# A change to a kernel

A Trainium2 kernel in Tile. Each change is traced through the code before it is run; then its result is given, and at the end why.

## The inputs

From the reference program:

~~~python
kernel_name = 'mk_decoder_postln_d4_seqx_r8_1b4884'
~~~

The reference program's inputs, by name, type and shape:

~~~text
x: float32 [128, 64, 128]
ctx_1024: float32 [128, 64, 128]
mask_BxS2_ik0: int32 [128, 64]
mask_Bx1xSxS2_bk0: bool [128, 1, 64, 64]
L0_attn_gate_w: float32 [128, 8]
L0_attn_gate_b: float32 [8]
L0_attn_w1: float32 [8, 128, 512]
L0_attn_b1: float32 [8, 512]
L0_attn_w2: float32 [8, 512, 128]
L0_attn_b2: float32 [8, 128]
L0_xattn_Wq: float32 [128, 128]
L0_xattn_bq: float32 [128]
L0_xattn_Wk: float32 [128, 128]
L0_xattn_bk: float32 [128]
L0_xattn_Wv: float32 [128, 128]
L0_xattn_bv: float32 [128]
L0_ffn_W1: float32 [512, 128]
L0_ffn_b1: float32 [512]
L0_ffn_W2: float32 [128, 512]
L0_ffn_b2: float32 [128]
L1_attn_Wq: float32 [128, 128]
L1_attn_Wk: float32 [128, 128]
L1_attn_Wv: float32 [128, 128]
L1_attn_Wo: float32 [128, 128]
L1_attn_lambda_q1: float32 [8]
L1_attn_lambda_k1: float32 [8]
L1_attn_lambda_q2: float32 [8]
L1_attn_lambda_k2: float32 [8]
L1_xattn_W_q: float32 [128, 128]
L1_xattn_W_k: float32 [128, 128]
L1_xattn_W_v: float32 [128, 128]
L1_xattn_b_v: float32 [128]
L1_xattn_W_o: float32 [128, 128]
L1_xattn_b_o: float32 [128]
L1_ffn_router_w: float32 [32, 128]
L1_ffn_router_b: float32 [32]
L1_ffn_weights1: float32 [32, 128, 32]
L1_ffn_bias1: float32 [32, 32]
L1_ffn_weights2: float32 [32, 32, 128]
L1_ffn_bias2: float32 [32, 128]
L2_attn_Wq: float32 [128, 128]
L2_attn_Wk: float32 [64, 128]
L2_attn_Wv: float32 [64, 128]
L2_attn_Wo: float32 [128, 128]
L2_attn_bo: float32 [128]
L2_xattn_q_w: float32 [128, 128]
L2_xattn_q_b: float32 [128]
L2_xattn_k_w: float32 [128, 128]
L2_xattn_k_b: float32 [128]
L2_xattn_v_w: float32 [128, 128]
L2_xattn_v_b: float32 [128]
L2_ffn_dw_kernel: float32 [128, 1, 3]
L2_ffn_dw_bias: float32 [128]
L2_ffn_pw_w: float32 [128, 128]
L2_ffn_pw_b: float32 [128]
L2_ffn_router_w: float32 [8, 128]
L2_ffn_router_b: float32 [8]
L2_ffn_expert_w: float32 [8, 128, 128]
L2_ffn_expert_b: float32 [8, 128]
L2_ffn_out_w: float32 [128, 128]
L2_ffn_out_b: float32 [128]
L2_ffn_norm_w: float32 [128]
L2_ffn_ff_down_w: float32 [32, 128]
L2_ffn_ff_down_b: float32 [32]
L2_ffn_ff_up_w: float32 [128, 32]
L2_ffn_ff_up_b: float32 [128]
L3_attn_W_qkva: float32 [384, 128]
L3_attn_gamma: float32 [128]
L3_xattn_Wq: float32 [128, 128]
L3_xattn_bq: float32 [128]
L3_xattn_Wk: float32 [128, 128]
L3_xattn_bk: float32 [128]
L3_xattn_Wv: float32 [128, 128]
L3_xattn_bv: float32 [128]
L3_xattn_Wo: float32 [128, 128]
L3_xattn_bo: float32 [128]
L3_ffn_wg: float32 [128, 8]
L3_ffn_W1: float32 [8, 128, 512]
L3_ffn_b1: float32 [8, 512]
L3_ffn_W2: float32 [8, 512, 128]
L3_ffn_b2: float32 [8, 128]
~~~

## The kernel

This version passes the check below. Parts that the changes do not touch are left out, as marked.

~~~python
import math
from contextlib import ExitStack
import numpy as np
import concourse.bass as bass
import concourse.tile as tile
from concourse import mybir
from concourse.masks import make_identity
from concourse._compat import with_exitstack
F32 = mybir.dt.float32
F16 = mybir.dt.float16
BF16 = mybir.dt.bfloat16
I32 = mybir.dt.int32
# ... lines 13 to 18 left out
P = 128
B, S, D = 128, 64, 128
NTOK = B * S
TPC = 4
CT = TPC * P
BPC = CT // S
NC = NTOK // CT
H, HD = 16, 8
FF, FK = 512, 4
# ... lines 28 to 32 left out
GT = 256
NG = 2 * NTOK // GT + E8 - 1
# ... lines 35 to 42 left out
SPACES = {
    "big": (8 * 512, 3), "qx": (8 * CT // 2, 3), "vx": (BPC * 8 * 34 + 32, 2), "e": (1024, 2),
    "wts": (11 * P, 2), "tab": (1024, 2), "qk": (2 * CT, 2), "w": (BPC * (S + 2), 11), "t": (256, 4),
# ... lines 46 to 50 left out
LAYER_WEIGHTS = ["l0x", "l0f", "l1a", "l1x", "l1f", "l2a", "l2x", "l2f", "l3a", "l3x"]
# ... lines 52 to 55 left out
def _rope_tables():
# ... lines 57 to 62 left out
    sc = (sv[None, :] ** power[:, None]).astype(f32)
    sc = np.concatenate([sc, sc], axis=-1)
    c, s = np.cos(freqs), np.sin(freqs)
    rows = [np.tile(t.T, (H, 1))[_PERM] for t in (c * sc, s * sc, c * (1.0 / sc), s * (1.0 / sc))]
    return np.stack(rows, 1).astype(f32)
def _constants():
# ... lines 69 to 73 left out
    vm2 = (par[:, None] == np.arange(2)[None]).astype(f32)
# ... lines 75 to 77 left out
    group = np.broadcast_to(np.arange(NG), (P, NG)).astype(f32)
    ids = np.arange(NTOK // P)[None, :, None] * P + p[:, None, None] + NTOK * np.arange(2)
    out["small"] = np.concatenate([vm2, rev8, rev32, iota8, group, p[:, None], ids.transpose(0, 2, 1).reshape(P, -1)], 1).astype(f32)
# ... lines 81 to 87 left out
    out["alibi"] = alibi.reshape(S, 16, CT).astype(f16)
    n, i = np.arange(8)[:, None, None], np.arange(2)[None, None, :]
    shift = np.broadcast_to(((i == np.arange(16)[:, None, None, None] // 8) & (n == np.arange(16)[:, None, None, None] % 8))[..., None], (16, 8, 2, 2, 256))
    out["shift"] = (SHIFT_K * shift.reshape(16, 16, CT)).astype(f16)
    out["padq"] = np.full((1, 8 * CT), KEEP_Q, f16)
# ... lines 93 to 106 left out
for _n, _w in (("vm2", 2), ("rev8", 8), ("rev32", 32), ("iota8", 8), ("group", NG), ("part", 1), ("ids", 2 * NTOK // P)):
# ... lines 108 to 123 left out
_WEIGHTS = {
# ... lines 125 to 130 left out
    "l0x": lambda i: [_square(i["L0_xattn_Wq"])],
# ... lines 132 to 135 left out
    "l2a": lambda i: _heads(
        [i["L2_attn_Wq"].T] + [np.repeat(i[f"L2_attn_W{n}"].reshape(8, HD, D), 2, axis=0).reshape(P, D).T for n in "kv"] + [i["L2_attn_Wo"].T]
# ... lines 138 to 148 left out
_NBLOCKS = {"l0x": 1, "l0f": 8, "l1a": 6, "l1x": 2, "l1f": 8, "l2a": 4, "l2x": 1, "l2f": 11, "l3a": 3, "l3x": 2}
_COLS = [
    ("l0xbq", 1, lambda i: i["L0_xattn_bq"][:, None]),
# ... lines 152 to 171 left out
_ROWS = [
    ("l0xbv", lambda i: i["L0_xattn_bv"]),
    ("l0fb2", lambda i: i["L0_ffn_b2"]),
# ... lines 175 to 188 left out
    at, o = {}, 0
    for n, w in names_widths:
        at[n] = (o, o + w)
# ... lines 192 to 212 left out
def tile_decoder(ctx: ExitStack, tc: tile.TileContext, a, out):
    nc = tc.nc
    const = ctx.enter_context(tc.tile_pool(name="const", bufs=1))
    space = ctx.enter_context(tc.tile_pool(name="space", bufs=2))
    sm = ctx.enter_context(tc.tile_pool(name="sm", bufs=2))
    psA = ctx.enter_context(tc.tile_pool(name="psA", bufs=2, space=PSUM))
    psB = ctx.enter_context(tc.tile_pool(name="psB", bufs=4, space=PSUM))
    dram = ctx.enter_context(tc.tile_pool(name="dram", bufs=1, space=DRAM))
    mm = nc.tensor.matmul
    V, A, G = nc.vector, nc.scalar, nc.gpsimd
# ... lines 223 to 229 left out
    def work(tag, shape=(P, 512), name=None, dt=F32):
        tag, name = tag if tag in SPACES else OWN.get(tag, "w"), name or tag
        width, bufs = SPACES[tag]
        t = space.tile([P, width], F32, tag=tag, name=name, bufs=bufs)
        n = math.prod(shape[1:])
        t = t if dt == F32 else t.bitcast(dt)
        t = t[: shape[0], :n]
        if len(shape) > 2:
            ax = "abc"[: len(shape) - 1]
            t = t.rearrange(f"p ({' '.join(ax)}) -> p {' '.join(ax)}", **dict(zip(ax[1:], shape[2:])))
        return t
    X = [const.tile([P, TPC, D], F32, tag=f"x{c}", name=f"x{c}") for c in range(NC)]
    for c in range(NC):
        nc.sync.dma_start(out=X[c], in_=x_in[c])
# ... lines 244 to 258 left out
    def col(n):
        return cols[:, _COL_AT[n][0] : _COL_AT[n][1]]
    def row(n):
        return rows[:, _ROW_AT[n][0] : _ROW_AT[n][1]]
    def sc(n):
        return small[:, _SMALL[n][0] : _SMALL[n][1]]
# ... lines 265 to 268 left out
    def bank(name):
        return psB.tile([P, 512], F32, tag="m", name=name)
    def transposed(src, name, bias=None, scale=None, pad=False):
        ps = bank(f"{name}_ps")
        for t in range(TPC):
            nc.tensor.transpose(ps[:, t * P : (t + 1) * P], src[:, t, :], ident)
        dst = work(name)
        if bias is not None:
            A.activation(dst, ps, AF.Identity, bias=bias)
        elif scale is not None:
            A.activation(dst, ps, AF.Identity, scale=scale)
        else:
            A.copy(dst, ps)
        return dst
# ... lines 283 to 292 left out
    def layernorm(c, r, store=False):
        st = sm.tile([P, TPC, 6], F32, tag="lnst", name="lnst")
        mv = sm.tile([P, TPC, 2], F32, tag="lnmv", name="lnmv")
        for t in range(TPC):
            V.bn_stats(st[:, t, :], r[:, t, :])
        for t in range(TPC):
            V.bn_aggr(mv[:, t, :], st[:, t, :])
# ... lines 300 to 303 left out
        G.tensor_tensor(X[c], r, y[:, :, None].to_broadcast([P, TPC, D]), ALU.mult)
        if store:
            nc.sync.dma_start(out=out_v[c], in_=X[c])
    def with_bias(c, name):
        xb = work("xb", (P, TPC, D))
        G.tensor_tensor(xb, X[c], row(name)[:, None, :].to_broadcast([P, TPC, D]), ALU.add)
        return xb
    def add_norm(c, y, base=None):
        r = work("r", (P, TPC, D))
        V.tensor_tensor(r, y.rearrange("p (t d) -> p t d", t=TPC), X[c] if base is None else base, ALU.add)
        layernorm(c, r)
    def pipelined(items, first, second, before=None):
        st = {}
        last = len(items) - 1
        def slot(n):
            if n == 0 and before:
                before()
            if n <= last:
                st[n] = first(items[n])
            if n:
                second(items[n - 1], st.pop(n - 1))
        return [lambda n=n: slot(n) for n in range(last + 2)]
    def staged(items, *stages):
        def slot(n):
            parts = [stages[k](items[n - k]) for k in range(len(stages)) if 0 <= n - k < len(items)]
            while parts:
                parts = [p for p in parts if next(p, parts) is not parts]
        return [lambda n=n: slot(n) for n in range(len(items) + len(stages) - 1)]
    def spread(items, stage, every):
        active = []
        def slot(n):
            if n % every == 0:
                active.append(stage(items[n // every]))
# ... lines 337 to 342 left out
    def first_of(l, n, revn, shape, name, s=None, oh=None):
        m = sm.tile([*shape, 1], F32, tag=f"fo_m{shape[1]}_{n}", name=f"{name}_m")
        full = [*shape, n]
        V.tensor_reduce(m[:, :, 0], l, AX.X, ALU.max)
# ... lines 347 to 350 left out
        V.tensor_tensor(s, s, sc(revn)[:, None, :].to_broadcast(full), ALU.mult)
        k = sm.tile([*shape, 1], F32, tag=f"fo_k{shape[1]}_{n}", name=f"{name}_k")
        V.tensor_reduce(k[:, :, 0], s, AX.X, ALU.max)
        V.tensor_tensor(oh, s, k.to_broadcast(full), ALU.is_equal)
        return oh, m
    def logits(srcT, w, n, bias, name):
        ps = bank(f"{name}_ps")
# ... lines 358 to 361 left out
        V.tensor_tensor(l, v, bias[:, None, :].to_broadcast([P, TPC, n]), ALU.add)
        return l
    def top2(l, name):
# ... lines 365 to 371 left out
        A.activation(d, d, AF.Tanh, scale=0.5)
# ... lines 373 to 389 left out
    k0_dram = dram.tile([NC, P, CT], F32, tag="k0_dram", name="k0_dram")
    k_dram = dram.tile([NC, 3, 2, P, CT], F16, tag="k_dram", name="k_dram")
# ... lines 392 to 394 left out
    def context(c):
# ... lines 396 to 398 left out
        k = bank("k_ps")
        mm(k, w_ctx[:, 0, :], cT, start=True, stop=True)
        k0 = work("k0")
        A.activation(k0, k, AF.Identity, bias=col("l0xbk"))
        nc.sync.dma_start(out=k0_dram[c], in_=k0)
        t = work("qx", (P, 6, CT), "kk", F16)
        for n, bias in enumerate((None, "l2xbk", "l3xbk")):
            k = bank("k_ps")
            mm(k, w_ctx[:, 1 + n, :], cT, start=True, stop=True)
            split(t[:, 2 * n : 2 * n + 2], 1, k, bias and col(bias))
        nc.sync.dma_start(out=k_dram[c].rearrange("n s p t -> p (n s) t"), in_=t)
        vo = work("vx", (P, TPC, 4 * D), "vo")
        for t in range(TPC):
            v = bank("v_ps")
            mm(v, cT[:, t * P : (t + 1) * P], w_ctx[:, 4:8, :].rearrange("p n d -> p (n d)"), start=True, stop=True)
            (A.copy if t % 2 else V.tensor_copy)(vo[:, t, :], v)
        dst = v_dram[c * CT : (c + 1) * CT].rearrange("(t p) n d -> p t (n d)", p=P)
        nc.sync.dma_start(out=dst, in_=vo)
    NT = NTOK // P
    def tmp(name, shape=(P, NT), dt=F32):
        return sm.tile(list(shape), dt, tag=f"nt_{name}", name=f"nt_{name}", bufs=1)
    def moe_top2():
        buf = dram.tile([NG * GT, XW], F32, tag="moe_x", name="moe_x")
        yt = dram.tile([2 * NTOK, D], F32, tag="moe_y", name="moe_y")
        rows_p = NG * GT // P
# ... lines 424 to 431 left out
        def gate(c, xT):
            ps = bank("lg_ps")
            for t in range(TPC):
                mm(ps[:, t * E8 : (t + 1) * E8], xT[:, t * P : (t + 1) * P], col("gatew"), start=True, stop=True)
            v = ps[:, : TPC * E8].rearrange("p (t e) -> p t e", t=TPC)
            V.tensor_tensor(lg[:, c * TPC : (c + 1) * TPC, :], v, row("gateb")[:, None, :].to_broadcast([P, TPC, E8]), ALU.add)
        for f in pipelined(range(NC), lambda c: transposed(X[c], "xT"), gate):
# ... lines 439 to 442 left out
        wt = tmp("wt", (P, 2, NT))
        d = tmp("d")
        V.tensor_tensor(d, m1[:, :, 0], m2[:, :, 0], ALU.subtract)
        A.activation(wt[:, 0], d, AF.Sigmoid)
        A.activation(wt[:, 1], d, AF.Sigmoid, scale=-1.0)
# ... lines 448 to 450 left out
        inn, tot = bank("in_ps"), bank("tot_ps")
        mm(inn, sq[:, 1, :], ohf, start=True, stop=True)
        mm(tot, sq[:, 2, :], ohf, start=True, stop=True)
        ahead, one = work("ahead", full), tmp("one")
# ... lines 455 to 459 left out
        cnt, last, gi = tmp("cnt", (P, E8)), tmp("last", (P, E8)), tmp("gi", (P, E8), I32)
# ... lines 461 to 469 left out
        slot, si = tmp("slot"), tmp("si", (P, 2, NT), I32)
        for n, o in enumerate((o1, o2)):
            V.tensor_tensor(o, o, ahead, ALU.mult)
            V.tensor_reduce(slot, o, AX.X, ALU.add)
            V.tensor_copy(si[:, n], slot)
        of = tmp("of", (P, NG))
        wi = tmp("wi", (P, NG), dt=I32)
        le = work("big", (P, NG, E8), "le")
        V.tensor_tensor(le, last[:, None, :].to_broadcast([P, NG, E8]), sc("group")[:, :, None].to_broadcast([P, NG, E8]), ALU.is_le)
        V.tensor_reduce(of, le, AX.X, ALU.add)
        V.tensor_scalar(of, of, float(E8 - 1), float(P), ALU.min, ALU.mult)
        V.tensor_scalar(wi, of, sc("part"), None, ALU.add)
        ids = sc("ids").rearrange("p (n t) -> p n t", n=2)
        def send(c):
            for n in range(2):
                x = work(f"send{n}", (P, TPC, XW))
                V.tensor_copy(x[:, :, :D], X[c])
                V.tensor_copy(x[:, :, D], ids[:, n, c * TPC : (c + 1) * TPC])
                for t in range(TPC):
                    k = c * TPC + t
                    scatter(buf, si[:, n, k : k + 1], x[:, t, :], NG * GT, "moe_x")
# ... lines 491 to 502 left out
        def hidden(g):
            x, w = XG.pop(g), W_[g]
            to = sm.tile([P, GT // P], I32, tag="moe_to", name="moe_to", bufs=3)
            V.tensor_copy(to, x[:, :, D])
            ps = bank("xT_ps")
            for j in range(GT // P):
                nc.tensor.transpose(ps[:, j * P : (j + 1) * P], x[:, j, :D], ident)
            xT = work("xT", (P, GT))
            V.tensor_copy(xT, ps[:, :GT])
            hT = work("e", (P, FK, GT), "hT")
            ps = psA.tile([P, FK, GT], F32, tag="s", name="h_ps")
            for k in range(FK):
                mm(ps[:, k, :], w[:, k * P : (k + 1) * P], xT, start=True, stop=True)
            b = FF + FK * D
            for k in range(FK):
                A.activation(hT[:, k, :], ps[:, k, :], AF.Gelu_apprx_tanh, bias=w[:, b + k : b + k + 1])
            return hT, to
        def output(g, state):
            (hT, to), w = state, W_.pop(g)
            y = bank("y")
            for j in range(GT // P):
                for k in range(FK):
                    mm(y[:, j * P : (j + 1) * P], hT[:, k, j * P : (j + 1) * P], w[:, FF + k * D : FF + (k + 1) * D], start=(k == 0), stop=(k == FK - 1))
            yo = work("yo", (P, GT // P, D))
            b2 = w[:, None, EW - D :].to_broadcast([P, GT // P, D])
            V.tensor_tensor(yo, y[:, :GT].rearrange("p (j d) -> p j d", d=D), b2, ALU.add)
            for j in range(GT // P):
                scatter(yt, to[:, j : j + 1], yo[:, j, :], 2 * NTOK, "moe_y")
        def first(g):
            if g == 0:
                for n in range(4):
                    weights(n)
                begin(0)
                begin(1)
            if g + 4 < NG:
                weights(g + 4)
            if g + 2 < NG:
                begin(g + 2)
            return hidden(g)
        def combine(c):
# ... lines 543 to 564 stand in the diff
        t = work(name)
        if bias is None:
            A.copy(t, ps)
        else:
            A.activation(t, ps, AF.Identity, bias=bias)
        return t
# ... lines 571 to 611 stand in the diff
                    mm(
                        y[j * S : (j + 1) * S, f * 256 : (f + 1) * 256],
                        pT[:, f, j * S : (j + 1) * S],
# ... lines 615 to 625 stand in the diff
        for n in range(2):
            src = w[:, 4 * n : 4 * n + 4, :].rearrange("p k m -> p (k m)")
            t = work("tmp", (P, 512), "absw")
            s = sm.tile([P, 1], F32, tag="terns", name="terns")
            A.activation(t, src, AF.Abs)
            V.tensor_reduce(s, t, AX.X, ALU.add)
            ps = bank("tern_ps")
            mm(ps[:, 0:1], sq[:, 2, :], s, start=True, stop=True)
            V.tensor_scalar(s, ps[:, 0:1], 1.0 / (D * FF), 1e-8, ALU.mult, ALU.max)
            V.reciprocal(s, s)
            df = wt[:, n].rearrange("p k m -> p (k m)")
            V.tensor_scalar(df, src, s, None, ALU.mult)
            V.tensor_scalar(df, df, -1.0, 1.0, ALU.max, ALU.min)
            V.tensor_scalar(df, df, 12582912.0, None, ALU.add)
# ... lines 640 to 648 stand in the diff
                for j in range(2):
# ... lines 650 to 664 stand in the diff
    pad_dram = dram.tile([1, NTOK], F16, tag="pad_dram", name="pad_dram")
    def query_tiles():
        for i in range(NBUF):
            q = work("qx", (P, 8, CT), f"QX{i}", F16)
            G.memset(q.bitcast(F32), 0.0)
            QX.append(q)
    def key_tiles():
        KX[:] = [None] * NBUF
    def key_tile(b):
        if KX[b] is None:
            KX[b] = work("big", (P, 16, 2, CT // 2), f"KX{b}", F16)
            V.memset(KX[b].bitcast(F32), 0.0)
            nc.sync.dma_start(out=KX[b][SHIFT:].rearrange("p g i t -> p (g i t)"), in_=a["c_shift"])
    def set_eye(b, which):
        nc.sync.dma_start(out=QX[b][BIAS : BIAS + S], in_=a["c_eye"][which][:, None, :].to_broadcast([S, 8, CT]))
    def set_bias(b, src):
        dst = KX[b][BIAS : BIAS + S].rearrange("p g i t -> p (g i) t")
        if src is None:
            V.memset(KX[b][BIAS : BIAS + S].bitcast(F32), 0.0)
        else:
            nc.sync.dma_start(out=dst, in_=src)
    def value_tiles(diff):
        w = VW[diff]
        tiles = []
        for i in range(2):
            v = work("vx", (P, BPC * 8 * w + 32), f"VX{i}")
            G.memset(v, 0.0)
            vv = v[:, : BPC * 8 * w].rearrange("p (n w) -> p n w", w=w)
            for j in range(2):
                G.memset(vv[j * S : (j + 1) * S, :, w - 2 + j : w - 1 + j], 1.0)
            tiles.append(v)
        return tiles
    def split(t, n, ps, bias=None):
# ... lines 698 to 701 left out
        if bias is None:
            A.copy(hi, ps)
            V.tensor_tensor(lo, ps, hi, ALU.subtract)
        else:
            A.activation(hi, ps, AF.Identity, bias=bias)
            for l, p, h in [(lo[:, g], ps[:, g], hi[:, g]) for g in range(2)] if n else [(lo, ps, hi)]:
                V.scalar_tensor_tensor(l, p, bias, h, ALU.add, ALU.subtract)
    def mha(source, project, wv, finish, diff=False, table=None, before=None, cross=None):
        scale = 1.0 / math.sqrt(HD)
# ... lines 711 to 714 left out
        chunks_done[0] += NC
# ... lines 716 to 719 left out
        def pack(c):
# ... lines 721 to 723 left out
            t = work("qk", (P, parts, CT), "qkhl", F16)
            project(c, src[c], [t[:, n : n + 2] for n in range(0, parts, 2)])
# ... lines 726 to 728 left out
            kv = ks.rearrange("s (r n) t -> (s r) n t", n=8)
            nc.sync.dma_start(out=QX[b][PARTS : PARTS + 32], in_=qv)
            nc.sync.dma_start(out=QX[b][PARTS + 32 : PARTS + 48], in_=qv[0:16])
            for part, at in ((0, 0), (1, 0), (2, 16)):
                for i in range(2):
                    r = PARTS + 16 * part + 8 * i
                    nc.sync.dma_start(
                        out=KX[b][r : r + 8, :, i, :],
                        in_=kv[at + 8 * i : at + 8 * i + 8].rearrange("r n (g t) -> r (n g) t", g=2),
# ... lines 738 to 740 left out
        def values(c):
            if not VX:
                VX.extend(value_tiles(diff))
            x = src.pop(c)[-1]
            vv = VX[c % 2][:, : BPC * 8 * w].rearrange("p (s n w) -> p s n w", s=BPC, n=8)
            if cross is not None:
                t = work("vt", (P, BPC, S))
                for i in range(2):
                    h = slice(i * S, (i + 1) * S)
                    rows_c = v_dram[c * CT : (c + 1) * CT, cross, :].rearrange("(s k) (i d) -> i k s d", s=BPC, i=2)
                    nc.sync.dma_start(out=t[h], in_=rows_c[i])
                for i in range(2):
                    h = slice(i * S, (i + 1) * S)
                    (G.tensor_copy if i else A.copy)(vv[h, :, :, i * dh : (i + 1) * dh], t[h].rearrange("p s (n d) -> p s n d", n=8))
                return
            per = 4 if diff else 8
            for f in range(BPC // per):
                ps = bank("v_ps")
                for s in range(per):
                    for i in range(2):
                        rhs = wv if diff else wv[:, i * S : (i + 1) * S]
                        n = rhs.shape[-1]
                        mm(ps[i * S : (i + 1) * S, s * n : (s + 1) * n], x[:, (per * f + s) * S : (per * f + s + 1) * S], rhs, start=True, stop=True)
                for i in range(2):
                    h = slice(i * S, (i + 1) * S)
                    A.copy(vv[h, per * f : per * f + per, :, i * dh : (i + 1) * dh], ps[h].rearrange("p (s n d) -> p s n d", s=per, n=8))
# ... lines 767 to 770 left out
        def largest(c, t):
# ... lines 772 to 778 left out
            V.tensor_reduce(mx[c][:, t % 2].rearrange("p n i -> p (n i)"), s.rearrange("p n (i k) -> p (n i) k", i=2), AX.X, ALU.max)
        def shift(c, u):
            b = buf(c)
            mh = sm.tile([P, 2, 2, 8], F16, tag="mh", name="mh")
            V.tensor_scalar(mh.rearrange("p t i n -> p t n i"), mx.pop(c), -1.0 / SHIFT_K, None, ALU.mult)
# ... lines 784 to 789 left out
        def weights(c, t):
# ... lines 791 to 796 left out
            A.activation(es[c, t], s, AF.Exp, scale=scale)
        def weighted(c, t):
            e, vv = es.pop((c, t)), VX[c % 2]
# ... lines 800 to 802 left out
            if diff:
                av = bank("av_ps")[:, : 8 * w].rearrange("p (n w) -> p n w", n=8)
# ... lines 805 to 811 left out
            if t % 2 == 0:
                avs[c, t // 2] = bank("av_ps").rearrange("p (g q) -> p g q", g=2)
# ... lines 814 to 817 left out
        def heads(c, u):
            if diff:
                for t in (2 * u, 2 * u + 1):
                    av, r = avs.pop((c, t)), rcs[c][:, t]
# ... lines 822 to 828 left out
            A.copy(av, avs.pop((c, u)))
            ps = bank("o_ps")
# ... lines 831 to 842 left out
        def finishing(c, k):
            if k == 0:
                fin[c] = finish(c, os.pop(c))
# ... lines 846 to 848 left out
        def at(g, f, *args):
            plan.setdefault(g, []).append((f, args))
        nlam = []
        if diff:
            at(-7, lambda: nlam.append(lam_neg()))
        if before:
            at(-7, before)
        for c in range(NC):
# ... lines 857 to 859 left out
            at(g, values, c)
# ... lines 861 to 876 left out
    def out_projected(c, o, wo, bv=None, base=None):
        oT = transposed(o, "oT", bias=bv)
        base = with_bias(c, base) if base else None
        yield
        y = bank("y")
# ... lines 882 to 885 left out
    def lam_neg():
# ... lines 887 to 890 left out
        V.tensor_reduce(s, t, AX.X, ALU.add)
        A.activation(s, s, AF.Exp)
        n = const.tile([P, 1], F32, tag="nlam", name="nlam")
        V.tensor_tensor(n, s[:, 1:2], s[:, 0:1], ALU.subtract)
        V.tensor_scalar(n, n, -LAMBDA_INIT, None, ALU.add)
        return n
    def attn_diff():
        w = W[3]
        ps = bank("rot_ps")
        rot = work("tab", (P, 2, P), "wrot")
        for n in range(2):
            mm(ps[:, n * P : (n + 1) * P], w[:, 4 + n, :], sq[:, 0, :], start=True, stop=True)
        V.tensor_copy(rot, ps[:, : 2 * P].rearrange("p (n m) -> p n m", n=2))
        def project(c, src, t):
            full = [P, BPC, S]
            for n in range(2):
                d = []
                for k, wk in enumerate((w[:, n, :], rot[:, n, :])):
                    ps = bank("rope_ps")
                    mm(ps, wk, src[0], start=True, stop=True)
                    d.append(work("rope", full))
                    V.tensor_tensor(d[k], ps.rearrange("p (b s) -> p b s", b=BPC), rope[:, 2 * n + k, None, :].to_broadcast(full), ALU.mult)
                G.tensor_tensor(d[0], d[0], d[1], ALU.add)
                split(t[n], n, d[0].rearrange("p b s -> p (b s)"))
        def finish(c, o):
            s = work("tmp", (P, TPC, D), "sq")
            V.tensor_tensor(s, o, o, ALU.mult)
            ms = sm.tile([P, TPC * 8], F32, tag="ms32", name="ms32")
            V.tensor_reduce(ms, s.rearrange("p t (h d) -> p (t h) d", h=8), AX.X, ALU.add)
            V.tensor_scalar(ms, ms, 1.0 / 16, 1e-5, ALU.mult, ALU.add)
            yield
            y = rsqrt(ms, TPC * 8, "rms")
            V.tensor_scalar(y, y, 1.0 - LAMBDA_INIT, None, ALU.mult)
            ov = o.rearrange("p t (h d) -> p (t h) d", h=8)
            V.tensor_tensor(ov, ov, y[:, :, None].to_broadcast([P, TPC * 8, 16]), ALU.mult)
# ... lines 926 to 931 stand in the diff
        return [transposed(X[c], "xT")]
    def projections(w, bq=None, queries=None):
        def project(c, src, t):
            for n, tn in enumerate(t):
                ps = bank("qk"[n] + "_ps")
                mm(ps, w[:, n, :], src[0], start=True, stop=True)
                b = col(bq) if bq else None
                if queries:
                    ps = queries(c, ps)
                split(tn, n, ps, b)
        return project
    def xattn_causal():
        w = W[4]
        def table(c, b):
            if c < NBUF:
                set_eye(b, 0)
                set_bias(b, a["c_causal"][:, None, :].to_broadcast([S, 32, CT // 2]))
        return mha(
            self_source, projections(w), None,
            lambda c, o: out_projected(c, o, w[:, 1, :], bv=col("l1xbv"), base="l1xbo"),
            table=table, cross=1,
        )
    def attn_alibi():
        w = W[6]
        key_tiles()
        def table(c, b):
            if c < NBUF:
                set_eye(b, 1)
                set_bias(b, a["c_alibi"].rearrange("q g (i t) -> q (g i) t", i=2))
        return mha(
            self_source, projections(w), w[:, 2, :],
            lambda c, o: out_projected(c, o, w[:, 3, :], base="l2abo"),
            table=table,
        )
    def xattn_padded():
# ... lines 967 to 970 left out
        ps = psB.tile([P, 1024], F16, tag="m", name="padT_ps")
# ... lines 972 to 975 left out
        def table(c, b):
# ... lines 977 to 979 left out
            for g in range(2):
                src = pad_dram[:, (2 * c + g) * CT // 2 : (2 * c + g + 1) * CT // 2]
                dst = KX[b][BIAS : BIAS + 1].rearrange("p (n g) i t -> p n g (i t)", g=2)[:, :, g]
                for i in range(2):
                    nc.sync.dma_start(out=dst[:, :, i * 256 : i * 256 + 256], in_=src[:, None, :].to_broadcast([1, 8, CT // 2]))
        def finish(c, o):
            r = work("r", (P, TPC, D))
            G.tensor_tensor(r, o, with_bias(c, "l2xbv"), ALU.add)
# ... lines 988 to 990 left out
    def xattn_masked():
# ... lines 992 to 999 left out
        def queries(c, ps):
            live = sm.tile([S, BPC], F16, tag="live", name="live")
            V.tensor_reduce(live, ms[c], AX.X, ALU.max)
            lp = bank("live_ps")
# ... lines 1004 to 1008 left out
            V.scalar_tensor_tensor(q, ps, col("l3xbq"), lv, ALU.add, ALU.mult)
            return q
        def table(c, b):
# ... lines 1012 to 1014 left out
            V.tensor_scalar(f.rearrange("q g (k s) -> q g s k", s=4), ms.pop(c).rearrange("q (g s) k -> q g s k", g=2), 0.0, KEEP_K, ALU.is_equal, ALU.mult)
            for g in range(2):
                dst = KX[b][BIAS : BIAS + S].rearrange("p (n g) i t -> p n g (i t)", g=2)[:, :, g]
                for i in range(2):
                    nc.sync.dma_start(out=dst[:, :, i * 256 : i * 256 + 256], in_=f[:, g, None, :].to_broadcast([S, 8, CT // 2]))
        return mha(
            source, projections(w, queries=queries), None,
            lambda c, o: out_projected(c, o, w[:, 1, :], bv=col("l3xbv"), base="l3xbo"),
            table=table, cross=3,
        )
    def ffn_routed():
# ... lines 1026 to 1032 left out
        b32 = work("tmp", (P, D), "b32")
# ... lines 1034 to 1036 left out
        part = work("tmp", (P, D), "b2_part", BF16)
# ... lines 1038 to 1047 left out
        st = {}
        def route(c):
            xT = transposed(X[c], "xT")
            yield
            l = logits(xT, col("l1fr"), E32, row("l1frb"), "lg32")
# ... lines 1053 to 1060 left out
            o16 = work("qk", (P, 2, CT), "ohT", BF16)
            A.copy(o16[:, 0], ps[:, :CT])
            G.tensor_scalar(o16[:, 1], o16[:, 0], -1.0, None, ALU.add)
            st[c] = [xT, o16]
            yield
        def hidden(c):
            xT, o16 = st[c]
            h = work("h", (P, 2 * FK, CT), "hT8")
            for k in range(0, 8, 2):
                ps = psA.tile([P, 2, 512], F32, tag="s", name="h_ps")
                for j in range(2):
                    mm(ps[:, j, :], sel[:, k + j, :], o16[:, 1], start=True, stop=False)
                    mm(ps[:, j, :], w[:, k + j, :], xT, start=False, stop=True)
                for j in range(2):
                    A.activation(h[:, k + j, :], ps[:, j, :], AF.Relu, bias=col("l1fb1")[:, k + j : k + j + 1])
                yield
            st[c] = [o16, h]
        def output(c):
            o16, h = st.pop(c)
            y = bank("y")
            for t in range(TPC):
                q = slice(t * P, (t + 1) * P)
                mm(y[:, q], o16[:, 0, q], b2, start=True, stop=False)
                for k in range(8):
                    mm(y[:, q], h[:, k, q], w2[:, k, :], start=False, stop=(k == 7))
                yield
            r = work("r", (P, TPC, D))
            rf = r.rearrange("p t d -> p (t d)")
            V.scalar_tensor_tensor(rf, y, 0.0, X[c].rearrange("p t d -> p (t d)"), ALU.max, ALU.add)
            layernorm(c, r)
            yield
        return staged(range(NC), route, hidden, output)
    def ffn_conv():
# ... lines 1094 to 1105 left out
        st, pair = {}, [None]
        def by_tokens(t):
            return t.rearrange("p (t d) -> p t d", t=TPC)
        def convolve(c):
            if c % 2 == 0:
                pair[0] = work("big", (P, 2, 3, CT), "l2f")
            own = [pair[0][:, c % 2, k, :] for k in range(3)]
            ps = bank("xT_ps")
            for t in range(TPC):
                nc.tensor.transpose(ps[:, t * P : (t + 1) * P], X[c][:, t, :], ident)
            xp = work("kT", (P, BPC, S + 2), "xp")
# ... lines 1117 to 1119 left out
            xc = work("qT", (P, BPC, S), "xc")
            A.activation(xc, xp[:, :, 0:S], AF.Identity, bias=col("dwb"), scale=col("dw")[:, 0:1])
            for k in (1, 2):
                V.scalar_tensor_tensor(xc, xp[:, :, k : k + S], col("dw")[:, k : k + 1], xc, ALU.mult, ALU.add)
            yield
            ps = bank("pw_ps")
            mm(ps, w[:, 0, :], xc.rearrange("p b s -> p (b s)"), start=True, stop=True)
            A.activation(own[2], ps, AF.Silu, bias=col("pwb"))
# ... lines 1128 to 1130 left out
            G.tensor_tensor(by_tokens(own[1]), X[c], row("outb")[:, None, :].to_broadcast([P, TPC, D]), ALU.add)
            st[c] = own
            yield
        def route(c):
            own = st[c]
            ps = bank("pwT_ps")
# ... lines 1137 to 1140 left out
            l = logits(own[0], col("l2fr"), E8, row("l2frb"), "lg")
            yield
            own.append(top2(l, "t2"))
            yield
        def experts(c):
            x1T, _, comb, rw = st[c]
# ... lines 1147 to 1164 left out
        def combine(c):
            _, acc, comb, _ = st[c]
            cT = transposed(by_tokens(comb), "combT")
            yield
            z = bank("z")
            for t in range(TPC):
                q = slice(t * P, (t + 1) * P)
                mm(z[:, q], cT[:, q], w[:, 9, :], start=True, stop=True)
            V.tensor_tensor(acc, acc, z, ALU.add)
            s = work("tmp", name="sq")
            A.activation(s, acc, AF.Square)
            yield
            ms = sm.tile([P, TPC], F32, tag="ms4", name="ms4")
            V.tensor_reduce(ms, by_tokens(s), AX.X, ALU.add)
            V.tensor_scalar(ms, ms, 1.0 / D, 1e-6, ALU.mult, ALU.add)
            y = rsqrt(ms, TPC, "rms")
            yield
            for t in range(TPC):
                h = by_tokens(acc)[:, t, :]
                V.scalar_tensor_tensor(h, h, y[:, t : t + 1], row("normw"), ALU.mult, ALU.mult)
            yield
        def end(c):
            h = by_tokens(st.pop(c)[1])
            hT = transposed(h, "oT")
            base = with_bias(c, "upb")
            G.tensor_tensor(base, base, h, ALU.add)
            yield
            ps = bank("dn_ps")
            mm(ps[:32, :], col("downw"), hT, start=True, stop=True)
            g = work("tmp", (32, 512), "g32")
            A.activation(g, ps[:32, :], AF.Gelu, bias=col("downb")[:32])
            yield
            u = bank("u")
# ... lines 1198 to 1202 left out
        return staged(range(NC), convolve, route, experts, combine, end)
    def attn_scan():
        w = W[9]
        st = {}
        def normed(c):
            s = work("tmp", (P, TPC, D), "sq")
            ss = sm.tile([P, TPC], F32, tag="ms4", name="ms4")
            for t in range(TPC):
                A.activation(s[:, t, :], X[c][:, t, :], AF.Square, accum_out=ss[:, t : t + 1])
# ... lines 1212 to 1216 left out
            st[c] = work("o", (P, TPC, D), "xn")
            G.tensor_tensor(st[c], X[c], y[:, :, None].to_broadcast([P, TPC, D]), ALU.mult)
            yield
        def project(c):
            xT = transposed(st.pop(c), "xT", scale=col("gamma"))
            yield
            q = bank("q_ps")
            mm(q, w[:, 0, :], xT, start=True, stop=True)
            ps = psA.tile([P, 2, 512], F32, tag="s", name="kva_ps")
            for k in range(2):
                mm(ps[:, 1 - k, :], w[:, 2 - k, :], xT, start=True, stop=True)
            yield
            g = work("qT", name="gate")
            A.activation(g, ps[:, 1, :], AF.Sigmoid)
            G.memset(g.rearrange("p (b s) -> p b s", b=BPC)[:, :, 0:1], 0.0)
            h = st[c] = work("kT", name="scan")
            V.tensor_tensor_scan(h, g, ps[:, 0, :], 0.0, ALU.mult, ALU.add)
            V.tensor_tensor(h, h, q, ALU.mult)
            yield
        def end(c):
            h = st.pop(c)
            y = bank("y")
# ... lines 1239 to 1243 left out
        return staged(range(NC), normed, project, end)
# ... lines 1245 to 1255 left out
    def ffn_switch():
        taken = {}
        def route(c):
# ... lines 1259 to 1261 left out
            xT = transposed(X[c], "xT")
            ps = bank("lg_ps")
            for t in range(TPC):
                mm(ps[:, t * E8 : (t + 1) * E8], xT[:, t * P : (t + 1) * P], col("wg"), start=True, stop=True)
# ... lines 1266 to 1272 left out
            ps = bank("in_ps")
# ... lines 1274 to 1279 left out
            if c:
                V.tensor_copy(n[:, 0], taken.pop(c - 1)[:, TPC])
# ... lines 1282 to 1289 left out
            V.tensor_reduce(rank, ahead, AX.X, ALU.add)
            V.tensor_tensor(ahead, oh, sc("iota8")[:, None, :].to_broadcast(full), ALU.mult)
            V.tensor_reduce(slot, ahead, AX.X, ALU.add)
# ... lines 1293 to 1297 left out
            V.tensor_reduce(cw, l, AX.X, ALU.add)
            V.reciprocal(cw, cw)
            V.tensor_copy(x[:, :, D], sc("ids")[:, c * TPC : (c + 1) * TPC])
            A.copy(x[:, :, :D], X[c])
# ... lines 1302 to 1304 left out
            layernorm(c, X[c], store=True)
# ... lines 1306 to 1308 left out
        w, st = {}, {}
        def load(eg):
# ... lines 1311 to 1315 left out
            x = st[eg] = work("eb", (RP, n, SW))
            nc.sync.dma_start(out=x, in_=buf[e * RCAP : (e + 1) * RCAP, :].rearrange("(p i) d -> p i d", p=RP)[:, i0 : i0 + n, :])
            yield
        def hidden(eg):
            e, g = eg
            x, n = st[eg], GROUPS[g][1]
            ps = bank("ebT_ps")
            for i in range(n):
                nc.tensor.transpose(ps[:, i * RP : (i + 1) * RP], x[:, i, :D], ident[:RP, :RP])
            xT = work("xT")
            V.tensor_copy(xT[:, : n * RP], ps[:, : n * RP])
            yield
            hT = work("vx", (P, FK, 512), "hT")
            for k in range(0, FK, 2):
                ps = psA.tile([P, 2, 512], F32, tag="s", name="h_ps")
                for j in range(2):
                    mm(ps[:, j, : n * RP], w[e][:, (k + j) * P : (k + j + 1) * P], xT[:, : n * RP], start=True, stop=True)
                for j in range(2):
                    b = FF + FK * D + k + j
                    A.activation(hT[:, k + j, : n * RP], ps[:, j, : n * RP], AF.Gelu, bias=w[e][:, b : b + 1])
                yield
            st[eg] = (x, hT)
        def output(eg):
            e, g = eg
            x, hT = st.pop(eg)
            n = GROUPS[g][1]
            y = bank("y")
            for i in range(n):
                for k in range(FK):
                    mm(y[:RP, i * P : (i + 1) * P], hT[:, k, i * RP : (i + 1) * RP], w[e][:, FF + k * D : FF + (k + 1) * D], start=(k == 0), stop=(k == FK - 1))
                if i % 2:
                    yield
            r = work("r", (RP, n, D))
            V.tensor_tensor(r, y[:RP, : n * P].rearrange("p (i d) -> p i d", i=n), w[e][:RP, None, EW - D :].to_broadcast([RP, n, D]), ALU.add)
            for i in range(n):
                V.scalar_tensor_tensor(r[:, i, :], r[:, i, :], x[:, i, D + 1 : D + 2], x[:, i, :D], ALU.mult, ALU.add)
            yield
            s = sm.tile([P, TPC, 6], F32, tag="lnst", name="lnst")[:RP, :n]
            mv = sm.tile([P, TPC, 2], F32, tag="lnmv", name="lnmv")[:RP, :n]
            for i in range(n):
                V.bn_stats(s[:, i, :], r[:, i, :])
            for i in range(n):
                V.bn_aggr(mv[:, i, :], s[:, i, :])
            v = sm.tile([P, TPC], F32, tag="lnv", name="lnv")
            if n < TPC:
                V.memset(v, 1.0)
            V.tensor_scalar(v[:RP, :n], mv[:, :, 1], LN_EPS, None, ALU.add)
            yv = rsqrt(v, TPC, "ln", RP)[:RP, :n]
            nm = sm.tile([P, TPC], F32, tag="sw_nm", name="sw_nm")[:RP, :n]
            V.scalar_tensor_tensor(nm, mv[:, :, 0], -1.0, yv, ALU.mult, ALU.mult)
            to = sm.tile([P, TPC], I32, tag="sw_to", name="sw_to")[:RP, :n]
            V.tensor_copy(to, x[:, :, D])
            yield
            for i in range(n):
                A.activation(r[:, i, :], r[:, i, :], AF.Identity, scale=yv[:, i : i + 1], bias=nm[:, i : i + 1])
                scatter(out, to[:, i : i + 1], r[:, i, :], NTOK, "out")
# ... lines 1372 to 1378 stand in the diff
    for n, (step, lead) in enumerate(steps):
        while playing and len(playing[-1]) > lead:
            playing = [p for p in playing if p]
            for p in playing:
# ... lines 1383 to 1389 stand in the diff
        playing = [p for p in playing if p]
        for p in playing:
            p.pop(0)()
def kernel(**inputs):
    import concourse.bacc as bacc
    from concourse.bass_utils import run_bass_kernel_spmd as run
    nc = bacc.Bacc("TRN2", target_bir_lowering=False, num_devices=1)
    arrays = {f"in_{n}_dram": v for n, v in _laid_out(inputs).items()}
    aps = {
        n[3:-5]: nc.dram_tensor(n, v.shape, mybir.dt.from_np(v.dtype), kind="ExternalInput").ap() for n, v in arrays.items()
    }
    out = nc.dram_tensor("out_0_dram", (NTOK, D), F32, kind="ExternalOutput").ap()
    with tile.TileContext(nc, schedule_with_timeline_sim=True) as tc:
        tile_decoder(tc, aps, out)
    r = run(nc, [arrays], core_ids=[0])
    return r.results[0]["out_0_dram"].reshape(B, S, D)
~~~

## The check

Each version is built for the chip and then run in the instruction-level simulator with its race detector on. The run must end, and the outputs must be finite and agree with the reference within bounds. A version can fail by a data race, a semaphore race, a deadlock, NaN or inf, wrong values, a read of memory that it has not written, or a refusal by the build. The simulator fills memory that was never written with NaN and refuses most reads of bytes that still belong to an earlier tile. Tile gives a tile its slot at its first write; tiles of one tag take their slots in the order in which the code first writes them, while other ready work may be reordered; a deadlock over slots is found when the kernel is built.

## Change 1, to the kernel above

~~~diff
--- before.py
+++ after.py
@@ -543,22 +543,24 @@
             y = work("e", (P, 2, TPC, D), "yt")
             for n in range(2):
                 nc.sync.dma_start(out=y[:, n], in_=yt[n * NTOK + c * CT : n * NTOK + (c + 1) * CT, :].rearrange("(t p) d -> p t d", p=P))
+            yield
             for n in range(2):
                 for t in range(TPC):
                     k = c * TPC + t
                     A.activation(y[:, n, t, :], y[:, n, t, :], AF.Copy, scale=wt[:, n, k : k + 1])
+            yield
             r = work("r", (P, TPC, D))
             V.tensor_tensor(r, y[:, 0], y[:, 1], ALU.add)
             V.tensor_tensor(r, r, X[c], ALU.add)
+            yield
             layernorm(c, r)
+            yield
+        combined.append(combine)
         def sending(c):
             context(c)
             send(c)
-        return (
-            [lambda c=c: sending(c) for c in range(NC)]
-            + pipelined(range(NG), first, output)
-            + [lambda c=c: combine(c) for c in range(NC)]
-        )
+        return [lambda c=c: sending(c) for c in range(NC)] + pipelined(range(NG), first, output)
+    combined = []
     def projected(w, srcT, name, bias=None):
         ps = bank(f"{name}_ps")
         mm(ps, w, srcT, start=True, stop=True)
@@ -571,41 +573,53 @@
     def xattn_single():
         w = W[1]
         scale = 1.0 / math.sqrt(D)
-        def scores(c):
-            xT = transposed(X[c], "xT")
-            qT = projected(w[:, 0, :], xT, "qT", col("l0xbq"))
-            kT = work("kT")
-            nc.sync.dma_start(out=kT, in_=k0_dram[c])
-            vz = work("e", (P, 4, 2, D), "vz")
-            v = work("v1", (P, 2, 2, D))
+        st = {}
+        def project(c):
+            kv = work("qx", (P, 4, CT), "l0x")
+            nc.sync.dma_start(out=kv[:, 1], in_=k0_dram[c])
+            v = kv[:, 2].rearrange("p (f j d) -> p f j d", f=2, j=2)
             for i in range(2):
                 src = v_dram[c * CT : (c + 1) * CT, 0, :].rearrange("(f i j k) d -> i f k j d", f=2, i=2, j=2)[i]
                 for f in range(2):
                     nc.sync.dma_start(out=v[i * S : (i + 1) * S, f], in_=src[f])
-            for i in range(2):
-                A.activation(vz[:, :, i, :], v.rearrange("p f j d -> p (f j) d"), AF.Copy, scale=sc("vm2")[:, i : i + 1])
-            xb = with_bias(c, "l0xbv")
+            xT = transposed(X[c], "xT")
+            yield
+            ps = bank("qT_ps")
+            mm(ps, w[:, 0, :], xT, start=True, stop=True)
+            A.activation(kv[:, 0], ps, AF.Identity, bias=col("l0xbq"))
+            st[c] = kv
+            yield
+        def scores(c):
+            qT, kT, v, e = (st[c][:, k] for k in range(4))
             s = psA.tile([P, TPC, S], F32, tag="s", name="s1_ps")
             for p in range(TPC):
                 for j in range(2):
                     b = slice((2 * p + j) * S, (2 * p + j + 1) * S)
                     mm(s[j * S : (j + 1) * S, p, :], qT[:, b], kT[:, b], start=True, stop=True)
+            vz = work("vx", (P, 4, 2, D), "vz")
+            for i in range(2):
+                A.activation(vz[:, :, i, :], v.rearrange("p (n d) -> p n d", n=4), AF.Copy, scale=sc("vm2")[:, i : i + 1])
+            yield
             m = sm.tile([P, TPC, 1], F32, tag="m1", name="m1")
             V.tensor_reduce(m[:, :, 0], s, AX.X, ALU.max)
-            e = work("tmp", (P, TPC, S), "e1")
+            e = e[:, : TPC * S].rearrange("p (t k) -> p t k", t=TPC)
             V.tensor_tensor(e, s, m.to_broadcast([P, TPC, S]), ALU.subtract)
             A.activation(e, e, AF.Exp, scale=scale)
+            yield
             den = sm.tile([P, TPC], F32, tag="den1", name="den1")
             V.tensor_reduce(den, e, AX.X, ALU.add)
             V.reciprocal(den, den)
-            return e, vz, den, xb
-        def values(c, state):
-            e, vz, den, xb = state
+            st[c] = e, vz, den
+            yield
+        def values(c):
+            e, vz, den = st.pop(c)
             ps = bank("p1_ps")
             for f in range(2):
                 nc.tensor.transpose(ps[:, f * P : (f + 1) * P], e[:, 2 * f : 2 * f + 2, :].rearrange("p n k -> p (n k)"), ident)
             pT = work("t1", (P, 2, P), "p1T")
             A.copy(pT, ps[:, : 2 * P].rearrange("p (f q) -> p f q", f=2))
+            xb = with_bias(c, "l0xbv")
+            yield
             y = bank("y")
             for f in range(2):
                 for j in range(2):
@@ -615,11 +629,14 @@
                         vz[:, 2 * f + j].rearrange("p i d -> p (i d)"),
                         start=True, stop=True,
                     )
+            yield
             r = work("r", (P, TPC, D))
             for t in range(TPC):
                 V.scalar_tensor_tensor(r[:, t, :], y[:, t * P : (t + 1) * P], den[:, t : t + 1], xb[:, t, :], ALU.mult, ALU.add)
+            yield
             layernorm(c, r)
-        return pipelined(range(NC), scores, values)
+            yield
+        return staged(range(NC), combined[0], project, scores, values)
     def ffn_ternary():
         w = W[2]
         wt = work("tab", (P, 2, FK, P), "tern")
@@ -640,9 +657,10 @@
             V.tensor_scalar(df, df, 12582912.0, None, ALU.subtract)
             V.tensor_tensor(df, df, src, ALU.subtract)
             V.tensor_tensor(df, df, src, ALU.add)
+        st = {}
         def hidden(c):
             xT = transposed(X[c], "xT")
-            xb = with_bias(c, "l0fb2")
+            yield
             hT = work("h", (P, FK, 512), "hT")
             for k in range(0, FK, 2):
                 ps = psA.tile([P, 2, 512], F32, tag="s", name="h_ps")
@@ -650,15 +668,20 @@
                     mm(ps[:, j, :], wt[:, 0, k + j, :], xT, start=True, stop=True)
                 for j in range(2):
                     A.activation(hT[:, k + j, :], ps[:, j, :], AF.Gelu, bias=col("l0fb1")[:, k + j : k + j + 1])
-            return hT, xb
-        def output(c, state):
-            hT, xb = state
+                yield
+            st[c] = hT
+        def output(c):
+            hT = st.pop(c)
+            xb = with_bias(c, "l0fb2")
             y = bank("y")
             for t in range(TPC):
                 for k in range(FK):
                     mm(y[:, t * P : (t + 1) * P], hT[:, k, t * P : (t + 1) * P], wt[:, 1, k, :], start=(k == 0), stop=(k == FK - 1))
+                if t % 2:
+                    yield
             add_norm(c, y, xb)
-        return pipelined(range(NC), hidden, output)
+            yield
+        return staged(range(NC), hidden, output)
     VW = {False: 2 * HD + 2, True: 4 * HD + 2}
     KX, QX = [], []
     qk_dram = [dram.tile([4, P, CT], F16, tag=f"qk_dram{i}", name=f"qk_dram{i}") for i in range(NBUF)]
@@ -926,6 +949,7 @@
             yield
             yield
             yield from out_projected(c, o, w[:, 3, :])
+        query_tiles()
         key_tiles()
         return mha(self_source, project, w[:, 2, :], finish, diff=True)
     def self_source(c):
@@ -1372,7 +1396,7 @@
             yield
         return spread(range(NC), route, 4) + staged(items, load, hidden, output)
     steps = [
-        (moe_top2, 0), (xattn_single, NC - 1), (ffn_ternary, 1), (attn_diff, 2), (xattn_causal, 17), (ffn_routed, 10),
+        (moe_top2, 0), (xattn_single, 0), (ffn_ternary, 13), (attn_diff, 2), (xattn_causal, 17), (ffn_routed, 10),
         (attn_alibi, 2), (xattn_padded, 18), (ffn_conv, 10), (attn_scan, 1), (xattn_masked, 2), (ffn_switch, 59),
     ]
     playing = []
@@ -1383,7 +1407,6 @@
                 p.pop(0)()
         load_weights(n + 1)
         if n == 1:
-            query_tiles()
             clear_buffer()
         playing.append(list(step()))
     while any(playing):
~~~

### Trace

1. The diff, in order.
 - `combine` becomes a generator and is appended to `combined`. Tags "e", `r`, and DRAM `yt`.
 - `moe_top2` returns only sends and expert slots.
 - `xattn_single` becomes `project`, `scores`, `values` behind `combined[0]`. q, k, v and e share one "qx" tile, `vz` moves to "vx", `with_bias` moves later.
 - `ffn_ternary` is staged, with `xb` made in `output`.
 - `query_tiles()` moves from n == 1 into `attn_diff`.
 - The leads change to `(xattn_single, 0), (ffn_ternary, 13)`.

2. Names and closures. Is `combined` bound when `moe_top2` appends to it? `combined = []` runs in the body of `tile_decoder`, before the `for n, (step, lead)` loop calls any step. Step 0 appends, and step 1 reads `combined[0]`. `combine` closes over `yt` and `wt`, which `moe_top2` still holds. Both names resolve.

3. Trip counts. NTOK = 8192, CT = 512, NC = 16. `xattn_single` has 16 + 4 - 1 = 19 slots. Lead 0 drains all `moe_top2` slots first, so every scatter to `yt` is emitted before the first `combine` load; Tile then tracks the read after the write on the DRAM tile. `ffn_ternary` starts when 13 xattn slots are left, so slots 0 to 5 have been played.

4. Is X[c] final when ternary reads it? `values(c)` runs in slot c + 3. Round k plays xattn slot k + 6, which is `values(k + 3)`, then ternary slot k, which is `hidden(k)`. First round: `values(3)`, then `hidden(0)`, with values(0) done in slot 3. Round 7: `values(10)`, then `hidden(7)`. Round 12 plays xattn slot 18, `values(15)`; `hidden(15)` is in round 15. Code order is right on every trip.

5. Inside xattn, slot n runs `combine(n)`, `project(n-1)`, `scores(n-2)`, `values(n-3)` round-robin. `project(c)` transposes X[c] one slot after the layernorm of `combine(c)`. `st[c] = kv` is set in project's second part, and `scores(c)` reads it in the next slot. `scores` replaces it with `(e, vz, den)` before its last yield, and `values` pops that one slot later. Slot 0 holds only combine and slot 18 only `values(15)`. `with_bias(c, "l0xbv")` reads X[c] after combine and before the layernorm of `values(c)`, which is the same value as before.

6. Does "qx" with 3 slots run out? Its width is 8*512/2 = 2048 words, and `(P, 4, CT)` is exactly 2048. kv(c) is first written by the k0 DMA in slot c + 1 and read in slot c + 2. Its plane 3 (`e`) is last read by the transposes of `values`, slot c + 3. kv(c+3) is first written in slot c + 4. At most three are live: kv(0), kv(1), kv(2) in slot 3, then kv(3) in slot 4 takes the slot of kv(0). No kv first write needs a tile whose last reader depends on it.

7. Who writes each plane of kv? Plane 0 by the Identity activation, plane 1 by the `k0_dram` DMA. Plane 2 is written by four DMAs, i in 0, 1 and f in 0, 1, covering 64 partitions and 256 words each, so all 128 partitions by 512 words. Plane 3 gets words 0 to 255 from `V.tensor_tensor(e, s, m...)`, and only `e[:, : TPC * S]` = 256 words is read. No unwritten word is read.

8. "vx" has 2 slots of 8*8*34 + 32 = 2208 words; `vz` needs 1024. vz(c) is written in slot c + 2 and last read by the y matmuls in slot c + 3, where vz(c+1) is also live. vz(c+2) comes in slot c + 4. `den1` follows the same pattern in `sm`, 2 buffers: den(c) is read in part 4 of slot c + 3, den(c+1) is written in part 3 of that slot, den(c+2) one slot later. `m1` and the "e" tile y stay within a slot. All counts hold.

9. QX moves. Could a kv tile be requested after QX takes the three slots for good? `attn_diff` has lead 2 on ternary's 17 slots, so it is called after 15 rounds, and xattn's 13 remaining slots are gone by then. The memsets of QX follow every kv access, and Tile orders them by slot release. The printed uses of QX, in `pack` and `set_eye`, belong to `mha` slots built after `query_tiles()`. `clear_buffer` still runs at n == 1, and its body is left out; the printed lines show no tie to QX. The same 15 rounds put `value_tiles` in "vx" after the last vz.

10. Weights. "wts" has 2 slots. `load_weights(3)` at n == 2 waits for W[1], which xattn reads for 13 more rounds. W[3] is first read in `attn_diff`, later in code, and no reader of W[1] depends on it. The scheduler may place other ready DMAs ahead of that one, so the wait ends.

11. Ternary. `st[c] = hT` executes when `hidden` is resumed after its last yield, still inside the slot because `staged` runs generators to exhaustion. `output(c)` pops it one slot later. The old `pipelined` form also kept two hT live. `xb` reads X[c] before add_norm, with no write between.

12. PSUM. psA holds two 2-bank tiles and psB four banks, 8 in all. `s1_ps` is 256 words in one bank, written in part 1 and read in part 2. In psB, `y` lives over parts 3 to 4 of `values`, and over the parts of ternary's `output`; the transposes and `qT_ps` are drained in the part that fills them. Ternary's `y` accumulates region t over k = 0 to 3 with no other group opened in that bank in between. The Trainium skill's PSUM page says `first_mm` clears bits over a bank by quadrant; each region's group closes before the next opens, so no sum is lost. The matmuls of `hidden` between the yields go to other tiles.

13. The "w" tag, 11 slots. xT, xb and r all begin and end inside one slot call, and the xattn call ends before the ternary call begins. Dropping qT, kT and an xb carried across slots lowers the load. Engines stay legal: G works on SBUF only (`with_bias`, memset), while A and V read the PSUM tiles.

14. Forecast. No fault is found in the printed lines. The riskiest new access is kv(c+3) reusing the slot whose plane 3 feeds the `values(c)` transposes; it is closed by the last read in slot c + 3 against the first write in slot c + 4. The residue is the unprinted body of `clear_buffer`. The version is expected to pass.

Verdict before the run: it passes the check (chance of passing: 87 in 100).

### Result

The version passed the check.

## Why change 1 passed

A near version deadlocked:

~~~text
DeadlockException: Deadlock detected!
Tile w_l1a_4957 (needed by I-4958, InstDMACopy from kernel.py::254) is waiting for a slot of tag 'wts' of pool 'space' (bufs=2); all of that tag's slots are held by w_l0f_4399, w_l0x_131.
Tile l0x_4459 (needed by I-4460, InstDMACopy from kernel.py::579) is waiting for a slot of tag 'qx' of pool 'space' (bufs=3); all of that tag's slots are held by QX0_4401, QX1_4403, QX2_4405.
Tile yt_4988 (needed by I-4989, InstDMACopy from kernel.py::545) is waiting for a slot of tag 'e' of pool 'space' (bufs=2); all of that tag's slots are held by yt_4713, yt_4835.
[cut]
~~~

From that version to this one:

~~~diff
--- before.py
+++ after.py
@@ -950,4 +950,5 @@
             yield
             yield from out_projected(c, o, w[:, 3, :])
+        query_tiles()
         key_tiles()
         return mha(self_source, project, w[:, 2, :], finish, diff=True)
@@ -1407,5 +1408,4 @@
         load_weights(n + 1)
         if n == 1:
-            query_tiles()
             clear_buffer()
         playing.append(list(step()))
~~~

The easiest place to break was the "qx" tag: 3 slots, now also used by `kv = work("qx", (P, 4, CT), "l0x")`. `query_tiles` takes one "qx" tile for each `QX{i}` and keeps them in `QX` for the attention layers. Before change 1, `xattn_single` used no "qx" tile, so an early `query_tiles()` did no harm.

The near version still calls it at `if n == 1:`, ahead of `xattn_single`. Its message lists `l0x_4459` waiting for "qx" with all three slots held by `QX0_4401`, `QX1_4403` and `QX2_4405`. Those tiles are needed by later layers, so the first kv, whose first write is the `k0_dram` load, never gets a slot. The waits on 'wts' and 'e' are likely downstream of that one: `w_l0x_131` is still needed by `project`, whose kv cannot be written.

The passing version calls `query_tiles()` inside `attn_diff`. That step is built only when `ffn_ternary` has 2 of its 17 slots left, after 15 rounds, while `xattn_single` had 13 slots left when those rounds began. Every kv tile is then earlier in code than the QX memsets. Among themselves the kv tiles need 3 slots: kv(0) is last read in slot 3 and kv(3) is first written in slot 4. The rule is first-write slot order within a tag, as the check states and the message shows.

On a chip. No chip run of this version is shown, and a pass in the simulator leaves that open.

The trace in hindsight. The forecast was right. Step 9 decided it, with step 6 for the rotation of kv tiles. Step 8 is false in "den(c) is read in part 4 of slot c + 3": the `scalar_tensor_tensor` that reads `den` is in part 3 of `values`. Step 10 is false in "which xattn reads for 13 more rounds": `w[:, 0, :]` is read only in `project`, last in slot 16, so 11 more rounds. Step 12 is false in "`y` lives over parts 3 to 4 of `values`": it is written in part 2 and read in part 3. None of these changes the slot counts. Step 13 rests on the left-out `OWN` map for its tags, and step 9 leaves `clear_buffer` open; the pass settles both for the checker.

To carry over. When a change puts a stage's tiles on a tag whose slots a later stage holds for long, check that the long-held tiles are first written after the last short-lived tile of the earlier stage, and count the short-lived ones against `bufs`.
